# A change to a kernel

A Trainium2 kernel in raw Bass. Each change is traced through the code before it is run; then its result is given, and at the end why.

## The inputs

From the reference program:

~~~python
kernel_name = 'mk_decoder_preln_d1_seqx_r4_e86fe8'
~~~

The reference program's inputs, by name, type and shape:

~~~text
x: float32 [16, 256, 512]
fside_S2_0: float32 [256]
ctx_2048: float32 [16, 256, 512]
L0_attn_w_qkv: float32 [1536, 512]
L0_attn_w_proj: float32 [512, 512]
L0_xattn_k: float32 [32, 512]
L0_ffn_gate_w: float32 [512, 1536]
L0_ffn_up_w: float32 [512, 1536]
L0_ffn_down_w: float32 [1536, 512]
L0_ffn_gate_scale: float32 [1536]
L0_ffn_up_scale: float32 [1536]
L0_ffn_down_scale: float32 [512]
~~~

## The kernel

This version passes the check below. Parts that the changes do not touch are left out, as marked.

~~~python
from contextlib import ExitStack
import concourse.bass as bass
from concourse import mybir
F32 = mybir.dt.float32
F16 = mybir.dt.float16
BF16 = mybir.dt.bfloat16
I16 = mybir.dt.int16
I32 = mybir.dt.int32
ALU = mybir.AluOpType
ACT = mybir.ActivationFunctionType
AXIS = mybir.AxisListType
P = 128
# ... lines 13 to 45 left out
def decoder_kernel(nc, x, skip, ctx_in, w_qkv, w_proj, k_turned, w_gate, w_up, w_down,
# ... lines 47 to 50 left out
    CB = C // P
    NT = N // P
    M_HEADS, M_POS = k_turned.shape[0], N // k_turned.shape[0]
    INNER = w_gate.shape[1]
    IB = INNER // P
    SCORE_SCALE = float(D) ** -0.5
    PAIRS = HEADS // 2
    HALVES = 2
    H_HEADS = HEADS // HALVES
    HP = PAIRS // HALVES
# ... lines 61 to 64 left out
    PIECE = 768
    PIECES = 2 * CB * INNER // PIECE
    NX, NPACK, NP = 8, 3, 3
    HIGH_ON_ACT = (1, 2, 3, 4, 5, 6, 7)
    with ExitStack() as ctx:
# ... lines 70 to 83 left out
        wmax = sb(ctx, "wmax", [P, 2, PIECES // 2], F32)
# ... lines 85 to 174 left out
        fnh = q("fnh", [P, GROUP, C], F16)
        fnl = q("fnl", [P, GROUP, C], F16)
        fT = q("fT", [P, CB, 2, GN], F16)
        sil = [q(f"sil{i}", [P, GN], F32) for i in range(2)]
        fu = [q(f"fu{i}", [P, GN], F32) for i in range(2)]
        fuH = q("fuH", [P, IB, GN], F16)
        fuL = [q(f"fuL{i}", [P, GN], F16) for i in range(IB - 4)]
        with ExitStack() as down_prep:
            d_raw = [sb(down_prep, f"d_raw{i}", [P, C], F32) for i in range(2)]
            d_pow = [sb(down_prep, f"d_pow{i}", [P, C], F32) for i in range(2)]
        fuL += [q(f"fuL{i}", [P, GN], F16) for i in range(IB - 4, IB)]
        yo = [q(f"yo{i}", [P, C], F32) for i in range(2)]
        x1_head = x1_dram.rearrange("(b h i) c -> h b i c", h=M_HEADS, i=M_POS)
        out_head = out.rearrange("b (h i) c -> h b i c", h=M_HEADS)
        ctx_head = ctx_in.rearrange("b (h i) c -> h b i c", h=M_HEADS)
        const_done = signal("const_done")
        C_IDENT, C_BASE, C_MASKS, C_PART1, C_ONCE = 2, 8, 13, 17, 22
        tables_in = signal("tables_in")
        x_in, x1_out, x1_last = signals("x_in", 4), signals("x1_out", NX), signals("x1_last", NT)
        wraw_in = signals("wraw_in", 4)
        vec_step, act_step, pool_step = signal("vec_step"), signal("act_step"), signal("pool_step")
        stats_done, var_done, shift_done, xn_done = signal("stats"), signal("var"), signal("shift"), signal("xn")
        xmax_done, c_done, inv_done = signal("xmax"), signal("c"), signal("inv")
        xround_done, diag_done = signal("xround"), signal("diag")
        cbc_pe, cbc_done, xqT_pe, xqT_done = signal("cbc_pe"), signal("cbc"), signal("xqT_pe"), signal("xqT")
        wsum_dve, wsum_act, wtot_pe, wscale_done = signal("wsum_dve"), signal("wsum_act"), signal("wtot_pe"), signal("wscale")
        tern_dve, tern_act, wtr_pe = signal("tern_dve"), signal("tern_act"), signal("wtr_pe")
        wT_act, wT_dve = signal("wT_act"), signal("wT_dve")
        tab_pe, tab_done = signal("tab_pe"), signal("tab")
        qk_pe, qk_scaled, qk_high, qk_low = signal("qk_pe"), signal("qk_scaled"), signal("qk_high"), signal("qk_low")
        first_low = signal("first_low")
        packed = signals("packed", NPACK)
        v_pe, v_high, v_low = signal("v_pe"), signal("v_high"), signal("v_low")
        s_pe, max_done = signal("s_pe"), signal("max")
        negmax_done, mT_pe, mT_high, mT_low = signal("negmax"), signal("mT_pe"), signal("mT_high"), signal("mT_low")
        st_pe, exp_done = signal("st_pe"), signal("exp")
        high_act, high_dve, low_done = signal("p_high_act"), signal("p_high_dve"), signal("p_low")
        pv_pe, pv_out = signal("pv_pe"), signal("pv_out")
        o_mult, omax_done, ostep_done, oscale_done = signal("o_mult"), signal("omax"), signal("ostep"), signal("oscale")
        o_sum, o_round, c2_done = signal("o_sum"), signal("o_round"), signal("c2")
        oqT_pe, oqT_done = signal("oqT_pe"), signal("oqT")
        proj_pe, x1_done = signal("proj_pe"), signal("x1")
        fw_in, fw_stored = signals("fw_in", 2), signal("fw_stored")
        fw_mask, fw_pow_done, fw_scaled, fw_added, fw_taken = (signal("fw_mask"), signal("fw_pow"), signal("fw_scaled"),
                                                               signal("fw_added"), signal("fw_taken"))
        m_xin, m_cin, m_tin = signals("m_xin", GROUP), signal("m_cin"), signal("m_tin")
        m_xrows = signals("m_xrows", 2)
        m_toep, m_var, m_rstd, m_shift, m_v = (signal("m_toep"), signal("m_var"), signal("m_rstd"),
                                               signal("m_shift"), signal("m_v"))
        m_split, m_turned, m_ojoin, m_xsum = signal("m_split"), signal("m_turned"), signal("m_ojoin"), signal("m_xsum")
        m_ctr, m_cT, m_vtr, m_vT = signal("m_ctr"), signal("m_cT"), signal("m_vtr"), signal("m_vT")
        m_kvk, m_g, m_ck, m_oc = signal("m_kvk"), signal("m_g"), signal("m_ck"), signal("m_oc")
        m_kv, m_kvp, m_kvs = signal("m_kv"), signal("m_kvp"), signal("m_kvs")
        m_own, m_sh, m_shc = signal("m_own"), signal("m_sh"), signal("m_shc")
        m_y, m_zm, m_z, m_o, m_x2 = signal("m_y"), signal("m_zm"), signal("m_z"), signal("m_o"), signal("m_x2")
        gate_up_in = signal("gate_up_in")
        d_in = signals("d_in", 2)
        d_pow_done, d_added, d_taken = signal("d_pow"), signal("d_added"), signal("d_taken")
        mx_done, mall_done, bound_done = signal("mx"), signal("mall"), signal("bound")
        f_var, f_rstd, f_shift, f_n, f_nh, f_nl = (signal("f_var"), signal("f_rstd"), signal("f_shift"),
                                                   signal("f_n"), signal("f_nh"), signal("f_nl"))
        f_turned = signal("f_turned")
# ... lines 237 to 243 stand in the diff
        NORM_AT, PROJECT_AT = -2 * PAIRS - 8 - LOAD_AHEAD, -PAIRS - 5
        PREFETCH_AT, PREFETCHED_AT = B * PAIRS - 2, B * PAIRS + PROB
        STEPS = range(PROJECT_AT, B * PAIRS + FINISH + 5)
        OUT_ROUND_AT, OUT_TURN_AT, OUT_COPY_AT, OUT_AT, X1_AT = (4, 5), (6, 7), (7, 8), (10, 11), (11, 12)
        NEXT_TURN_AT, NEXT_COPY_AT, NEXT_OUT_AT = (5, 6), (6, 7), 7
        def out_count(b, t):
            return 2 * b + t + 1 if b < B - 2 else 2 * (B - 2) + 2 * t + b - (B - 2) + 1
# ... lines 251 to 258 stand in the diff
            return n if 0 <= n < B * PAIRS else None
        def batches(t, begin, steps, first=0):
            for b in range(first, B):
                k = t - begin - b * PAIRS
                if 0 <= k < steps:
                    yield b, k
        def project_steps(t):
            for b, k in batches(t, PROJECT_AT, PAIRS + 13):
                if b > 0 or k >= PAIRS:
                    yield b, k
        def v_step(b, k, split):
            at = (FIRST_V_SPLIT_AT if split else FIRST_V_AT) if b == 0 else (V_SPLIT_AT if split else V_AT)
            return at.index(k) if k in at else None
        def halves(t):
            for use in range(max(0, t // HP - 2), t // HP + 1):
                k = t - (use + 1) * HP
                if 0 <= k < 4 and use < HALVES * B:
                    yield use, k
        MASK_AT, CLAMP_AT, FACTOR_AT, ADD_AT, TAKE_AT, STORE_AT = 2, 3, 4, 11, 12, 13
# ... lines 278 to 284 stand in the diff
            if p in HIGH_ON_ACT:
                return high_act, b * len(HIGH_ON_ACT) + HIGH_ON_ACT.index(p) + 1
            other = [i for i in range(PAIRS) if i not in HIGH_ON_ACT]
            return high_dve, b * len(other) + other.index(p) + 1
        W_ORDER = (1, 0, 2, 3)
        def wT_by_act(i, ob):
            return i == 0 or (i >= 2 and ob % 2 == 0)
        def wT_copies(i, ob, by_act):
            done = W_ORDER[:W_ORDER.index(i)]
            return (sum(wT_by_act(j, o) == by_act for j in done for o in range(WB))
                    + sum(wT_by_act(i, o) == by_act for o in range(ob + 1)))
        def w_turned(i, ob):
            return WB * W_ORDER.index(i) + ob + 1
        def low_made(n):
            on_dve = len(FIRST_LOW_ON_DVE)
            if n in FIRST_LOW_ON_DVE:
                return first_low, FIRST_LOW_ON_DVE.index(n) + 1
            return qk_low, n + 1 - (on_dve if n >= 4 else 0)
        def turning(t):
            for i, at in ((2, V_WEIGHTS_AT), (3, PROJ_WEIGHTS_AT)):
                if t in at:
                    yield i, range(2 * at.index(t), 2 * at.index(t) + 2)
        def wT_ready(w, i):
            w.wait_ge(wT_act, wT_copies(i, WB - 1, True))
            w.wait_ge(wT_dve, wT_copies(i, WB - 1, False))
        def qk_groups(s):
            return s % 2, 2 * (s // 2)
        def wait_packed(w, b):
            w.wait_ge(packed[b % NPACK], 16 * 4 * R * (b // NPACK + 1))
        def projected(w):
            w.wait_ge(xqT_pe, 2 * B)
            w.wait_ge(cbc_pe, B)
            w.wait_ge(qk_scaled, 4 * B)
            w.wait_ge(qk_high, 4 * B)
            w.wait_ge(*low_made(4 * B - 1))
            w.wait_ge(v_pe, 2 * B)
            for b in range(B - NPACK, B):
                wait_packed(w, b)
        def scored(w):
            projected(w)
            w.wait_ge(s_pe, B * PAIRS)
            w.wait_ge(st_pe, B * PAIRS)
        def x1_stored_but_two(w):
            for b in range(B - NX, B - 2):
                w.wait_ge(x1_out[b % NX], 16 * (b // NX + 1))
        def x1_stored(w, t):
            x1_stored_but_two(w)
            w.wait_ge(x1_last[t], 32)
        def part1_done(w):
            for t in range(NT):
                x1_stored(w, t)
            for h in range(2):
                w.wait_ge(m_xrows[h], 32)
            w.wait_ge(fw_stored, 16 * PIECES)
            w.wait_ge(fw_pow_done, PIECES)
            w.wait_ge(fw_taken, PIECES)
        HEAD_STEPS = 2 * LB
        GROUP_STEPS = GROUP * HEAD_STEPS
        NORM_STEPS, UNITS, UNIT_STEPS = 7, 2 * IB + 2 * GROUP, 2 * IB + 2 * GROUP + 3
        GROUP_NORM_AT = GROUP_STEPS + 2
        UNIT_AT = GROUP_NORM_AT + NORM_STEPS
        MIX_STEPS = M_HEADS * HEAD_STEPS
        ALL_STEPS = UNIT_AT + (GROUPS - 1) * GROUP_STEPS + UNIT_STEPS
# ... lines 348 to 400 left out
        def tensor_program(tensor):
# ... lines 402 to 468 left out
            def turn_max(use):
                bank = misc1.take(("mT", use), w, (mT_low, use + 1))
                w.wait_ge(negmax_done, use + 1)
                for t in range(NT):
                    made = T.transpose(bank[0:32, t * P:(t + 1) * P], negmax[use % 2][:, t, :], ident[:])
                made.then_inc(mT_pe, 1)
            def probabilities(n):
                b, p = divmod(n, PAIRS)
                use = n // HP
# ... lines 478 to 488 left out
                        scores(s_kq[:, 2 * hh + tile, :], h, tile, tile, False)
                    T.matmul(s_kq[:, 2 * hh:2 * hh + 2, :], pick[:, h % H_HEADS, :], nt[:, 0:N], start=False, stop=hh == 1)
                for hh in range(2):
                    h = 2 * p + hh
                    scores(s_kq[:, 4 + hh, :], h, 0, 1, hh == 0)
                    made = T.matmul(s_kq[:, 4 + hh, :], pick[:, h % H_HEADS, :], nt[:, P:N], start=False, stop=hh == 1)
                made.then_inc(st_pe, 1)
            def weigh(n):
                b, p = divmod(n, PAIRS)
                ph, pl, v = pH[n % NP], pL[n % 2], vHL[b % 3]
                acc = pv[:, 0:NT * 2 * (VW + D)].rearrange("p (t h w) -> p t h w", t=NT, h=2)
                w.wait_ge(*high_done(n))
                w.wait_ge(low_done, n + 1)
                w.wait_ge(v_high, 2 * b + 2)
                w.wait_ge(v_low, 2 * b + 2)
                w.wait_ge(const_done, C_ONCE)
                w.wait_ge(pv_out, n)
                for t in range(NT):
                    for hh in range(2):
                        for mt in range(t + 1):
                            block, h = 2 * hh + t if mt == t else 4 + hh, 2 * p + hh
                            T.matmul(acc[:, t, hh, :], ph[:, block, :], v[:, mt, h, :], start=mt == 0, stop=False)
                            made = T.matmul(acc[:, t, hh, :], pl[:, block, :], v[:, mt, h, :], start=False, stop=mt == t)
                made.then_inc(pv_pe, 1)
            def turn_oq(b, t):
                w.wait_ge(o_round, NT * b + t + 1)
                bank = misc1.take(("oqT", b, t), w, (oqT_done, 2 * b + t + 1))
                for cb in range(CB):
                    made = T.transpose(bank[:, cb * P:(cb + 1) * P], o_sb[:, t, cb * P:(cb + 1) * P], ident[:])
                made.then_inc(oqT_pe, 1)
            def project_out(b, t):
                bank = misc1.take(("proj", b, t), w, (x1_done, out_count(b, t)))
                w.wait_ge(oqT_done, 2 * b + t + 1)
                wT_ready(w, 3)
                for cb in range(CB):
                    made = T.matmul(bank[:], oqT[:, cb, t * P:(t + 1) * P], wprojT[:, cb, :],
                                    start=cb == 0, stop=cb == CB - 1)
                made.then_inc(proj_pe, 1)
            def turn_c(h, banks):
                bank = banks.take(("cT", h), w, (m_cT, h + 1))
                w.wait_ge(m_cin, 16 * (h + 1))
                for lb in range(LB):
                    made = T.transpose(bank[:, lb * P:(lb + 1) * P], c_sb[:, lb * P:(lb + 1) * P], ident[:])
                made.then_inc(m_ctr, 1)
            bank = misc1.take("tab", w, (tab_done, 1))
            w.wait_ge(const_done, C_BASE)
            w.wait_ge(tables_in, 48)
            T.transpose(bank[:, 0:2 * IB], rows_s[:], ident[0:2 * IB, 0:2 * IB]).then_inc(tab_pe, 1)
            weight_total(0, 4, 0)
            for j in range(2):
                turn_xq(0, j)
            turn_weights(1)
            turn_weights(0)
            spread_c(0)
            for g2 in range(4):
                multiply_qk(0, g2)
            for j in range(2):
                turn_xq(1, j)
            spread_c(1)
            for t in STEPS:
                if (n := pair(t, WEIGH)) is not None:
                    weigh(n)
                if (n := pair(t, 0)) is not None:
# ... lines 552 to 557 stand in the diff
                            turn_oq(b, OUT_TURN_AT.index(k))
                        if k in OUT_AT:
                            project_out(b, OUT_AT.index(k))
                    elif b == B - 2:
                        if k in NEXT_TURN_AT:
                            turn_oq(b, NEXT_TURN_AT.index(k))
                        if k == NEXT_OUT_AT:
                            project_out(b, 0)
                    elif k == 0:
                        turn_oq(b, 0)
                        project_out(b, 0)
                        project_out(b - 1, 1)
                        turn_oq(b, 1)
                        project_out(b, 1)
                for i, blocks in turning(t):
                    turn_weights(i, blocks)
                if t == OUT_SCALE_AT:
                    weight_total(4, 1, 1)
                for b, k in project_steps(t):
                    if k < 4:
                        multiply_qk(b, k)
                    elif (i := v_step(b, k, False)) is not None:
                        multiply_v(b, i)
                for b, k in batches(t, NORM_AT, LOAD_AHEAD + 11, 2):
                    for j in range(2):
                        if k == LOAD_AHEAD + X_TURN_AT[j]:
# ... lines 584 to 592 stand in the diff
            w.wait_ge(*misc1.freed[2])
            w.wait_ge(max_done, B * PAIRS)
            def turn_v(h):
                bank = misc2.take(("vT", h), w, (m_vT, h + 1))
                w.wait_ge(m_v, h + 1)
                for lb in range(LB):
                    made = T.transpose(bank[:, lb * P:(lb + 1) * P], v_sb[:, lb * P:(lb + 1) * P], ident[:])
                made.then_inc(m_vtr, 1)
            def prepare(h, k):
                if k == 2 and 0 < h < C_TURNED_FROM:
                    turn_c(h, misc2)
                if k == 3 and h < V_TURNED_FROM:
                    turn_v(h)
            def tap(h, d):
                return toep[h % 2][:, d * P:(d + 1) * P]
            def keys_values(h, kb, half):
                w.wait_ge(*kv_made(h, kb))
                return kv[LB * (h % 2) + kb][:, half * HB:(half + 1) * HB, :, :].rearrange("p b j i -> p (b j i)")
            def mix_shared(h, s):
                part, half = divmod(s, 2)
                w.wait_ge(m_kvs, 3 * (h - SHARED_FROM) + part + 1)
                w.wait_ge(m_zm, 2 * LB * GROUP)
                w.wait_ge(m_shc, n_shared(h, s) - 1)
                T.matmul(shared_bank[:], tap(h, (2, 0, 1)[part]),
                         (kv_sum, kv12, kv_sum)[part][:, half * HB:(half + 1) * HB, :, :].rearrange("p b j i -> p (b j i)"),
                         start=True, stop=True).then_inc(m_sh, 1)
            def mix(h, s):
                lb, half, n = row_of(h, s), s % 2, 2 * LB * h + s
                to = row_bank(n)[:]
                w.wait_ge(m_toep, h + 1)
                if h >= GROUP:
                    w.wait_ge(m_zm, n - 1)
                elif n >= 6:
                    w.wait_ge(m_zm, n - 5)
                if h < SHARED_FROM:
                    for kb in range(lb + 1):
                        made = T.matmul(to, tap(h, lb - kb), keys_values(h, kb, half), start=kb == 0, stop=kb == lb)
                elif lb == 0:
                    made = T.matmul(to, tap(h, 0), keys_values(h, 0, half), start=True, stop=True)
                elif lb == 2:
                    w.wait_ge(m_own, 2 * (h - SHARED_FROM) + 1)
                    made = T.matmul(to, toep_own[:, 0, :], keys_values(h, 1, half), start=True, stop=True)
                elif lb == 1:
                    w.wait_ge(m_own, 2 * (h - SHARED_FROM) + 2)
                    made = T.matmul(to, toep_own[:, 2, :], keys_values(h, 2, half), start=True, stop=True)
                else:
                    T.matmul(to, toep_own[:, 1, :], keys_values(h, 0, half), start=True, stop=False)
                    made = T.matmul(to, tap(h, 0), keys_values(h, 3, half), start=False, stop=True)
                made.then_inc(m_y, 1)
            def turn_back(h):
                bank = misc2.take(("o", h), w, outputs_added(h))
                w.wait_ge(m_oc, h + 1)
                for lb in range(LB):
                    made = T.transpose(bank[:, lb * P:(lb + 1) * P], oT[h % 2][:, lb, :], ident[:])
                made.then_inc(m_o, 1)
            def turn_fn(gi, cb):
                bank = misc2.take(("fT", gi, cb), w, (f_T, cb + 1))
                bb = bank[:].bitcast(F16).rearrange("p (s n) -> p s n", s=2)
                w.wait_ge(f_nh, GROUP * (gi + 1))
                w.wait_ge(f_nl, GROUP * (gi + 1))
                for part, src in ((0, fnh), (1, fnl)):
                    for t in range(GROUP):
# ... lines 655 to 707 left out
        def vector_program(vector):
            w = Waits(vector)
            chain = Chain(w, vec_step)
            def stats_in(b):
                xs, sm = x_sb[b % NX], small[b % 4]
                w.wait_ge(x_in[b % 4], 16 * (b // 4 + 1))
                if b >= 4:
                    w.wait_ge(v_low, 2 * (b - 3))
                    w.wait_ge(diag_done, b - 3)
                for t in range(NT):
                    chain.wait()
                    chain.step(V.bn_stats(stats[:, t, :], xs[:, t, :]))
                    chain.wait()
                    made = V.bn_aggr(sm[:, 2 * t:2 * t + 2], stats[:, t, :])
                    if t < NT - 1:
                        chain.step(made)
                made.then_inc(stats_done, 1)
# ... lines 725 to 745 left out
            def ternary(i):
                w.wait_ge(wscale_done, 1)
                w.wait_ge(wsum_act, 2)
                chain.step(V.tensor_scalar(wraw[i][:], wraw[i][:], ws[:, 1:2], ROUND, ALU.mult, ALU.add))
                chain.wait()
                chain.step(V.tensor_scalar(wraw[i][:], wraw[i][:], ROUND - 1.0, ROUND + 1.0, ALU.max, ALU.min))
                chain.wait()
                if i == 2:
                    w.wait_ge(wtr_pe, w_turned(0, WB - 1))
                V.tensor_scalar(tern[i % 2][:], wraw[i][:], ROUND, None, ALU.subtract).then_inc(tern_dve, 1)
# ... lines 756 to 794 left out
            def join_max(use):
                b, half = divmod(use, HALVES)
                bm, nm = blockmax[b % 2][:, half * HP:(half + 1) * HP, :], negmax[use % 2]
                w.wait_ge(const_done, C_PART1)
                w.wait_ge(max_done, HP * (use + 1))
                if use >= 2:
                    w.wait_ge(mT_pe, use - 1)
                V.tensor_reduce(out=nm[:, 1, 0:H_HEADS], in_=bm[:, :, 0:4].rearrange("p a (h m) -> p a h m", m=2),
                                op=ALU.min, axis=AXIS.X)
                V.tensor_reduce(out=nm[:, 0, 0:H_HEADS], in_=bm[:, :, 4:6].unsqueeze(3),
                                op=ALU.min, axis=AXIS.X).then_inc(negmax_done, 1)
            def low_max(use):
                nt, bank = nmT[use % 2], misc1.of["mT", use]
                w.wait_ge(mT_high, use + 1)
                V.tensor_tensor(nt[32:64, :], bank[0:32, 0:N], nt[0:32, :], ALU.subtract).then_inc(mT_low, 1)
# ... lines 810 to 850 left out
                am, step, inv, c2 = (osmall[:, NT * j:NT * (j + 1)] for j in range(4))
                rl = osmall[:, 4 * NT:4 * NT + NT * HEADS].rearrange("p (t h) -> p t h", t=NT)
                w.wait_ge(pv_out, PAIRS * B)
                chain.step(V.reciprocal(rl, raw[:, :, :, D]))
                chain.step(V.tensor_tensor(raw[:, 0, :, 0:D], raw[:, 0, :, 0:D], raw[:, 0, :, VW:VW + D], ALU.add))
                chain.wait()
                w.wait_ge(oqT_pe, 2 * b)
                w.wait_ge(ostep_done, b - 1)
                for t in range(NT):
                    if t == 1:
                        w.wait_ge(o_sum, B)
                    V.tensor_tensor(o_sb[:, t, 0:C].rearrange("p (h d) -> p h d", d=D), raw[:, t, :, 0:D],
                                    rl[:, t, :].unsqueeze(2).broadcast_to([P, HEADS, D]), ALU.mult).then_inc(o_mult, 1)
                    w.wait_ge(o_mult, b + t + 1)
                    V.tensor_reduce(out=am[:, t:t + 1], in_=o_sb[:, t, :], op=ALU.max, axis=AXIS.X,
                                    apply_absolute_value=True).then_inc(omax_done, 1)
                    if t == 0:
                        w.wait_ge(ostep_done, b + 1)
                        V.reciprocal(inv[:, 0:1], step[:, 0:1]).then_inc(oscale_done, 1)
                        w.wait_ge(c2_done, b)
                        add_out(b - 1, 0)
                w.wait_ge(ostep_done, b + 2)
                V.reciprocal(inv[:, 1:2], step[:, 1:2]).then_inc(oscale_done, 1)
                w.wait_ge(c2_done, b + 1)
                add_out(b, 0)
                add_out(b - 1, 1)
            def mask_piece(n):
                wT_ready(w, 3)
                w.wait_ge(fw_in[n % 2], 16 * (n // 2 + 1))
                if n >= 2:
                    w.wait_ge(fw_taken, n - 1)
                V.tensor_scalar(fw_pow[n % 2][:].bitcast(I32), fw_raw[n % 2][:].bitcast(I32), EXPONENT, None,
                                ALU.bitwise_and).then_inc(fw_mask, 1)
            def clamp_piece(n):
                m, at = divmod(n, PIECES // 2)
                w.wait_ge(fw_mask, n + 1)
                V.tensor_scalar(fw_pow[n % 2][:], fw_pow[n % 2][:], FP8_MIN_NORMAL, None, ALU.max, ALU.max,
                                accum_out=wmax[:, m, at:at + 1]).then_inc(fw_pow_done, 1)
            def weight_bound():
                chain.step(V.tensor_reduce(out=mx[:, 0:2], in_=wmax[:], op=ALU.max, axis=AXIS.X))
                w.wait_ge(tab_done, 1)
                chain.wait()
                V.tensor_reduce(out=mx[:, 2:4], in_=cols[:, 0:2 * IB].rearrange("p (m b) -> p m b", m=2), op=ALU.max,
                                axis=AXIS.X, apply_absolute_value=True).then_inc(mx_done, 1)
            stats_in(0)
            w.wait_ge(tab_pe, 1)
            V.tensor_copy(cols[:], misc1.of["tab"][:, 0:2 * IB]).then_inc(tab_done, 1)
            magnitude(0, WB, 0)
            max_in(0)
            magnitude(2, WB // 2, 2)
            scale_in(0)
            weight_scale(4, 3, 0, 0)
            ternary(1)
            chain.step(V.tensor_tensor(ws[:, 4:5], ws[:, 0:1], ws[:, 0:1], ALU.mult))
            chain.wait()
            V.tensor_scalar(ws[:, 4:5], ws[:, 4:5], SCORE_SCALE, None, ALU.mult).then_inc(wscale_done, 1)
            copy_weights(1)
            stats_in(1)
            chain.step(V.tensor_scalar(o_sb[:, :, C], ones[:, 0:NT], ws[:, 1:2], EPS, ALU.mult, ALU.mult))
            for g2 in range(4):
                scale_qk(0, g2)
            for g2 in FIRST_LOW_ON_DVE:
# ... lines 913 to 932 stand in the diff
                    if b < B - 1:
                        finish(b, k)
                    elif k == 0:
                        finish_last()
                for b, k in project_steps(t):
                    if 1 <= k < 5:
                        scale_qk(b, k - 1)
# ... lines 940 to 954 stand in the diff
                    clamp_piece(n)
                if t == WEIGHT_BOUND_AT:
                    weight_bound()
            scored(w)
            def prepare(h, k):
                xs, sm = x_grp[h // GROUP % 3][:, h % GROUP, :], mstat[h % 2]
                mean, var, rstd, opposite = (sm[:, 6 + j:7 + j] for j in range(4))
                if k == 0:
                    w.wait_ge(m_xin[h % GROUP], 16 * (h // GROUP + 1))
                    if h < 2:
                        w.wait_ge(m_xrows[h], 32)
                    else:
                        w.wait_ge(m_v, h - 1)
                    chain.step(V.bn_stats(sm[:, 0:6], xs))
                    chain.wait()
                    chain.step(V.bn_aggr(sm[:, 6:8], sm[:, 0:6]))
                    chain.wait()
                    V.tensor_scalar(opposite, mean, -1.0, None, ALU.mult).then_inc(m_var, 1)
                    V.tensor_scalar(rstd, var, EPS, None, ALU.add).then_inc(m_var, 1)
                if k in (4, 5) and not on_gpsimd(h):
                    lb = k - 4
                    w.wait_ge(m_cT, h + 1)
                    w.wait_ge(m_vT, h + 1)
                    if h >= 2:
                        w.wait_ge(m_y, 2 * LB * (h - 1))
                    V.tensor_tensor(
                        kv[LB * (h % 2) + lb][:],
                        vT[:, lb, :].rearrange("p (b i) -> p b i", b=B).unsqueeze(2).broadcast_to([P, B, M_POS, M_POS]),
                        cT[h % 2][:, lb, :].rearrange("p (b j) -> p b j", b=B).unsqueeze(3).broadcast_to([P, B, M_POS, M_POS]),
                        ALU.mult).then_inc(m_kv, 1)
            def sum_skip(h):
                w.wait_ge(m_kvk, h + 1)
                if h > 0:
                    w.wait_ge(m_ck, h)
                V.tensor_reduce(out=g_skip[:], in_=kv_skip[:], op=ALU.add, axis=AXIS.X).then_inc(m_g, 1)
            def weigh_sum(n):
                h, s = divmod(n, 2 * LB)
                lb, half = row_of(h, s), s % 2
                own = slice(half * HB * M_POS, (half + 1) * HB * M_POS)
                w.wait_ge(m_y, n + 1)
                w.wait_ge(m_cT, h + 1)
                bank = row_bank(n)
                y = bank[:].rearrange("p (b j i) -> p b j i", b=HB, i=M_POS)
                weight = cT[h % 2][:, lb, own].rearrange("p (b i) -> p b i", b=HB).unsqueeze(2).broadcast_to([P, HB, M_POS, M_POS])
                if h >= SHARED_FROM and lb > 0:
                    for step, part in enumerate({1: (1, 2), 2: (0, 1), 3: (0, 2)}[lb]):
                        w.wait_ge(m_shc, n_shared(h, 2 * part + half))
                        op = ALU.subtract if lb == 1 and step == 0 else ALU.add
                        chain.step(V.tensor_tensor(bank[:], shared[2 * part + half][:], bank[:], op))
                        chain.wait()
                w.wait_ge(m_z, n)
                V.tensor_tensor(z[:], y, weight, ALU.mult).then_inc(m_zm, 1)
                w.wait_ge(m_zm, n + 1)
                if h >= 2:
                    w.wait_ge(*outputs_read(h - 2))
                V.tensor_reduce(out=oT[h % 2][:, lb, own].rearrange("p (b j) -> p b j", b=HB),
                                in_=z[:], op=ALU.add, axis=AXIS.X).then_inc(m_z, 1)
            def add_mixed(h):
                xs = x_grp[h // GROUP % 3][:, h % GROUP, :]
                w.wait_ge(m_o, h + 1 - n_transfer(h + 1))
                V.tensor_tensor(xs, misc2.of["o", h][:], xs, ALU.add).then_inc(m_x2, 1)
            def fuse(gi, ib):
# ... lines 1017 to 1109 left out
        def scalar_program(scalar):
# ... lines 1111 to 1181 left out
            def high_max(use):
                w.wait_ge(mT_pe, use + 1)
                w.wait_ge(const_done, C_ONCE)
                if use >= 2:
                    w.wait_ge(st_pe, HP * (use - 1))
                S.activation(nmT[use % 2][0:32, :], misc1.of["mT", use][0:32, 0:N], ACT.Copy).then_inc(mT_high, 1)
# ... lines 1188 to 1232 left out
                b = B - 1
                osmall = osmalls[b % 2]
                am, step, inv, c2 = (osmall[:, NT * j:NT * (j + 1)] for j in range(4))
                w.wait_ge(c2_done, b - 1)
                w.wait_ge(x1_done, out_count(b - 2, 1))
                for t in range(NT):
                    w.wait_ge(omax_done, b + t + 1)
                    S.activation(step[:, t:t + 1], am[:, t:t + 1], ACT.Copy, scale=1.0 / 127.0).then_inc(ostep_done, 1)
                    w.wait_ge(oscale_done, b + t + 1)
                    S.activation(o_sb[:, t, 0:C], o_sb[:, t, 0:C], ACT.Copy, bias=ROUND, scale=inv[:, t:t + 1]).then_inc(o_round, 1)
                    if t == 0:
                        w.wait_ge(ostep_done, b + 1)
                    else:
                        copy_oqT(b, 0)
                        w.wait_ge(ostep_done, b + 2)
                    S.activation(c2[:, t:t + 1], step[:, t:t + 1], ACT.Copy, scale=ws[:, 5:6]).then_inc(c2_done, 1)
                copy_oqT(b, 1)
            def scale_piece(n):
                w.wait_ge(fw_pow_done, n + 1)
                S.activation(fw_pow[n % 2][:], fw_pow[n % 2][:], ACT.Copy, scale=FP8_STEP).then_inc(fw_scaled, 1)
            def turn_taps(h):
                w.wait_ge(m_tin, 16 * (h + 1))
                if h >= 2:
                    w.wait_ge(m_y, 2 * LB * (h - 1))
                S.activation(toep[h % 2][:], hankel[:, ::-1], ACT.Copy).then_inc(m_toep, 1)
            def copy_cT(h, banks):
                w.wait_ge(m_ctr, h + 1)
                if h >= 2:
                    w.wait_ge(m_z, 2 * LB * (h - 1))
                    w.wait_ge(m_ck, h - 1)
                S.activation(cT[h % 2][:].rearrange("p a b -> p (a b)"), banks.of["cT", h][:], ACT.Copy).then_inc(m_cT, 1)
            S.dma_start(rows_s[0:IB, :], gate_scale.rearrange("(b p) -> b p", p=P)).then_inc(tables_in, 16)
            S.dma_start(rows_s[IB:2 * IB, :], up_scale.rearrange("(b p) -> b p", p=P)).then_inc(tables_in, 16)
            S.dma_start(skips[:].rearrange("p h i -> p (h i)"), skip.rearrange("(o n) -> o n", o=1).broadcast_to([P, N])).then_inc(tables_in, 16)
            moments(0)
            normalise(0)
            magnitude(1, 0, 1)
            step_in(0)
            magnitude(2, WB // 2, 3)
            for i in range(NT):
                round_in(0, i)
            round_weights(0)
            diagonal(0)
            sign_weights(0)
            for j in range(2):
                copy_xqT(0, j)
            copy_weights(0)
            copy_c(0)
            moments(1)
            high_qk(0, 0)
            high_qk(0, 1)
            high_qk(0, 2)
            high_qk(0, 3)
            normalise(1)
            step_in(1)
            for i in range(NT):
                round_in(1, i)
            diagonal(1)
            for j in range(2):
                copy_xqT(1, j)
            copy_c(1)
            for t in STEPS:
                if (n := pair(t, WEIGHED)) is not None:
# ... lines 1296 to 1301 stand in the diff
                    high_part(n)
                for b, k in batches(t, FINISH, 14):
                    if b < B - 1:
                        finish(b, k)
                    elif k == 0:
                        finish_last()
                for b, k in project_steps(t):
                    if 2 <= k < 6:
                        high_qk(b, k - 2)
                for b, k in batches(t, NORM_AT, LOAD_AHEAD + 11, 2):
                    if k == LOAD_AHEAD + 1:
                        moments(b)
                    if k == LOAD_AHEAD + 3:
                        normalise(b)
                    if k == LOAD_AHEAD + 5:
                        step_in(b)
                    for i in range(NT):
                        if k == LOAD_AHEAD + X_ROUND_AT[i]:
                            round_in(b, i)
                    if k == LOAD_AHEAD + 8:
                        diagonal(b)
                    for j in range(2):
                        if k == LOAD_AHEAD + X_COPY_AT[j]:
# ... lines 1325 to 1333 stand in the diff
                if (n := piece(t, FACTOR_AT)) is not None:
                    scale_piece(n)
                if t == PREFETCHED_AT:
                    projected(w)
                    turn_taps(0)
                    copy_cT(0, misc1)
            scored(w)
            def prepare(h, k):
                if k == 0 and h > 0:
                    turn_taps(h)
                if k == (2 if h < V_TURNED_FROM else 1):
                    xs, sm = x_grp[h // GROUP % 3][:, h % GROUP, :], mstat[h % 2]
                    w.wait_ge(m_shift, h + 1)
                    if h < V_TURNED_FROM:
                        w.wait_ge(m_vtr, h)
                    else:
                        w.wait_ge(m_vT, h)
                    if n_transfer(h - 2) > 0:
                        w.wait_ge(m_xsum, n_transfer(h - 2))
                    S.activation(v_sb[:], xs, ACT.Identity, bias=sm[:, 9:10], scale=sm[:, 8:9]).then_inc(m_v, 1)
                if k == 2:
                    if h >= V_TURNED_FROM:
                        split_v(h)
                    if h >= C_TURNED_FROM:
                        join_c(h)
                    elif h > 0:
                        copy_cT(h, misc2)
                if k == 3 and h >= V_TURNED_FROM:
                    join_v(h)
                elif k == 3:
                    w.wait_ge(m_vtr, h + 1)
                    if h > 0:
                        w.wait_ge(m_kv, kv_counts(h)[0])
                        w.wait_ge(m_kvp, kv_counts(h)[1])
                    S.activation(vT[:].rearrange("p a b -> p (a b)"), misc2.of["vT", h][:], ACT.Copy).then_inc(m_vT, 1)
            def split(what, h, src):
                w.wait_ge(m_turned, 16 * (n_planes(what, h) - 1))
                S.activation(planes[:], words(src).rearrange("p n s -> p s n"), ACT.Copy).then_inc(m_split, 1)
            def join(dst, turned_to):
                return S.activation(words(dst), turned_to.bitcast(I16).rearrange("p (s n) -> p n s", s=2), ACT.Copy)
            def split_c(h):
                w.wait_ge(m_cin, 16 * (h + 1))
                split("c", h, c_sb[:])
            def split_v(h):
                w.wait_ge(m_v, h + 1)
                split("v", h, v_sb[:])
            def split_o(h):
                w.wait_ge(m_oc, h + 1)
                split("o", h, oT[h % 2][:].rearrange("p a b -> p (a b)"))
            def join_v(h):
                w.wait_ge(m_turned, 16 * n_planes("v", h))
                w.wait_ge(m_kv, kv_counts(h)[0])
                w.wait_ge(m_kvp, kv_counts(h)[1])
                join(vT[:].rearrange("p a b -> p (a b)"), v_sb[:]).then_inc(m_vT, 1)
            def join_c(h):
                w.wait_ge(m_turned, 16 * n_planes("c", h))
                w.wait_ge(m_z, 2 * LB * (h - 1))
                w.wait_ge(m_ck, h - 1)
                join(cT[h % 2][:].rearrange("p a b -> p (a b)"), c_sb[:]).then_inc(m_cT, 1)
            def join_o(h):
                w.wait_ge(m_turned, 16 * n_planes("o", h))
                w.wait_ge(m_vT, min(h + 3, M_HEADS))
# ... lines 1396 to 1463 left out
        def gpsimd_program(gpsimd):
# ... lines 1465 to 1537 left out
            for t in STEPS:
# ... lines 1539 to 1545 left out
                for b, k in batches(t, NORM_AT, LOAD_AHEAD + 11, 2):
                    if k == LOAD_AHEAD + 2:
# ... lines 1548 to 1685 left out
        def sync_program(sync):
# ... lines 1687 to 1712 left out
            def load_piece(n):
                if n >= PIECES:
                    return
                m, at = divmod(n, PIECES // 2)
# ... lines 1717 to 1721 left out
            def store_piece(n):
                m, at = divmod(n, PIECES // 2)
# ... lines 1724 to 1745 left out
            for t in STEPS:
# ... lines 1747 to 1752 left out
                for b, k in batches(t, NORM_AT, LOAD_AHEAD + 11, 4):
                    if k == 0:
                        load_x(b)
                if t == LOAD_PIECES_AT:
# ... lines 1757 to 1879 left out
~~~

## The check

Each version is built for the chip and then run in the instruction-level simulator with its race detector on. The run must end, and the outputs must be finite and agree with the reference within bounds. A version can fail by a data race, a semaphore race, a deadlock, NaN or inf, wrong values, a read of memory that it has not written, or a refusal by the build. The simulator fills memory that was never written with NaN and refuses most reads of bytes that still belong to an earlier tile.

## Change 1, to the kernel above

~~~diff
--- before.py
+++ after.py
@@ -237,7 +237,7 @@
         f_tr, f_T, f_gu, f_silu, f_fuse = signal("f_tr"), signal("f_T"), signal("f_gu"), signal("f_silu"), signal("f_fuse")
         f_fh, f_fl, f_down, f_y, f_out = signal("f_fh"), signal("f_fl"), signal("f_down"), signal("f_y"), signal("f_out")
         f_stored = signals("f_stored", 2)
-        PROB = HP + 4
+        PROB = HP + 2
         EXP, HIGH, LOW, WEIGH, WEIGHED = (PROB + i for i in (1, 2, 3, 4, 5))
         FINISH = WEIGHED + PAIRS
         LOAD_AHEAD = 3
@@ -251,8 +251,8 @@
         X_ROUND_AT, X_TURN_AT, X_COPY_AT = (6, 7), (8, 9), (9, 10)
         V_AT, V_SPLIT_AT = (13, 15), (14, 16)
         FIRST_V_AT, FIRST_V_SPLIT_AT = (17, 19), (18, 20)
-        V_WEIGHTS_AT, PROJ_WEIGHTS_AT, LOAD_PIECES_AT = (-1, 0), (1, 2), 3
-        OUT_SCALE_AT, OUT_SIGN_AT = -1, 0
+        V_WEIGHTS_AT, PROJ_WEIGHTS_AT, LOAD_PIECES_AT = (1, 2), (3, 5), 6
+        OUT_SCALE_AT, OUT_SIGN_AT = -1, 1
         FIRST_LOW_ON_DVE = (2, 3)
         def pair(t, lag):
             n = t - lag
@@ -278,7 +278,7 @@
         WEIGHT_BOUND_AT, REDUCE_AT = (PIECES - 1) * PAIRS + CLAMP_AT + 1, (B - 1) * PAIRS + FINISH + 1
         def piece(t, at):
             n, k = divmod(t - at, PAIRS)
-            return n if k == (0 if n else 4) and 0 <= n < PIECES else None
+            return n if k == (0 if n else 6) and 0 <= n < PIECES else None
         wq8 = wq8_dram.rearrange("m n p c -> m (n p c)").rearrange("m (n p c) -> m n p c", p=P, c=PIECE)
         def high_done(n):
             b, p = divmod(n, PAIRS)
@@ -552,6 +552,9 @@
                     row_max(n)
                 if (n := pair(t, PROB)) is not None:
                     probabilities(n)
+                for use, k in halves(t):
+                    if k == 0:
+                        turn_max(use)
                 for b, k in batches(t, FINISH, 14):
                     if b < B - 2:
                         if k in OUT_TURN_AT:
@@ -584,9 +587,6 @@
                             turn_xq(b, j)
                     if k == LOAD_AHEAD + 9:
                         spread_c(b)
-                for use, k in halves(t):
-                    if k == 1:
-                        turn_max(use)
                 if t == PREFETCHED_AT:
                     turn_c(0, misc1)
             misc2.freed[:] = misc1.freed[:2]
@@ -913,20 +913,22 @@
                 low_first(g2)
             max_in(1)
             scale_in(1)
+            stats_in(2)
             magnitude(3, WB, 4)
-            ternary(2)
             for t in STEPS:
                 if (n := pair(t, 1)) is not None:
                     take_max(n)
+                for use, k in halves(t):
+                    if k == 0:
+                        join_max(use)
                 for i, blocks in turning(t - 1):
                     copy_weights(i, blocks)
+                if t == OUT_SCALE_AT:
+                    ternary(2)
                 if t == OUT_SCALE_AT + 1:
                     weight_scale(1, 1, 2, 1)
                     w.wait_ge(wscale_done, 3)
                     chain.step(V.tensor_tensor(ws[:, 5:6], ws[:, 0:1], ws[:, 2:3], ALU.mult))
-                for use, k in halves(t):
-                    if k == 3:
-                        low_max(use)
                 if (n := pair(t, HIGH)) is not None and n % PAIRS not in HIGH_ON_ACT:
                     high_part(n)
                 for b, k in batches(t, FINISH, 14):
@@ -940,15 +942,15 @@
                     if (i := v_step(b, k, True)) is not None:
                         split_v(b, i)
                 for b, k in batches(t, NORM_AT, LOAD_AHEAD + 11, 2):
-                    if k == LOAD_AHEAD:
+                    if k == LOAD_AHEAD and b > 2:
                         stats_in(b)
                     elif k == LOAD_AHEAD + 4:
                         max_in(b)
                     elif k == LOAD_AHEAD + 5:
                         scale_in(b)
                 for use, k in halves(t):
-                    if k == 0:
-                        join_max(use)
+                    if k == 1:
+                        low_max(use)
                 if (n := piece(t, MASK_AT)) is not None:
                     mask_piece(n)
                 if (n := piece(t, CLAMP_AT)) is not None:
@@ -1296,6 +1298,9 @@
                     weighed(n)
                 if (n := pair(t, EXP)) is not None:
                     exponentials(n)
+                for use, k in halves(t):
+                    if k == 1:
+                        high_max(use)
                 for i, blocks in turning(t - 1):
                     copy_weights(i, blocks)
                 if (n := pair(t, HIGH)) is not None and n % PAIRS in HIGH_ON_ACT:
@@ -1325,9 +1330,6 @@
                             copy_xqT(b, j)
                     if k == LOAD_AHEAD + 10:
                         copy_c(b)
-                for use, k in halves(t):
-                    if k == 2:
-                        high_max(use)
                 if t == OUT_SIGN_AT:
                     round_weights(3)
                     sign_weights(3)
~~~

### Trace

1. Hunks in order.
   - `PROB` falls from `HP + 4` to `HP + 2`; `EXP`..`WEIGHED`, `FINISH`, `PREFETCHED_AT` and the end of `STEPS` move with it.
   - `V_WEIGHTS_AT`, `PROJ_WEIGHTS_AT`, `LOAD_PIECES_AT`, `OUT_SIGN_AT` move later (weights in `tern`, `wraw`, misc1 banks).
   - `piece`: the first piece has k = 6 instead of 4 (`fw_*`).
   - Tensor: `turn_max` moves from k = 1 at the end of a step to k = 0 after `probabilities` (misc1 take, `negmax`, `mT_pe`).
   - Vector: `stats_in(2)` goes before the loop; `ternary(2)` goes to step -1; `join_max` moves up within k = 0; `low_max` moves from k = 3 to k = 1.
   - Scalar: `high_max` moves from k = 2 to k = 1, after `exponentials`.

2. Sizes. `HIGH_ON_ACT` ends at 7 and `b * len(HIGH_ON_ACT)` counts per batch, which suggests PAIRS = 8 and HP = 4; the line that sets HEADS is left out. Then PROB = 6, EXP 7, HIGH 8, LOW 9, WEIGH 10, WEIGHED 11, FINISH 19, PROJECT_AT -13, NORM_AT -27.

3. Does the maximum chain still precede its consumer? For use u, k = 0 is step 4u+4.
   - Vector: `take_max(4u+3)` runs in that step through `pair(t, 1)`, then `join_max(u)` waits `max_done, HP * (use + 1)`. All increments it needs are issued earlier on the same queue. The wait, not queue order, covers the read of `blockmax`.
   - Tensor: `turn_max(u)` in the same step waits `negmax_done, use + 1`.
   - Step 4u+5: scalar `high_max` waits `mT_pe, use + 1`; vector `low_max` waits `mT_high, use + 1`.
   - Step 4u+6: `probabilities(4u)`. Its opening lines are left out, but the producer of `mT_low` stands one step earlier in program order.
   For u = 0 the steps are 4, 5, 6. For the last, u = 2B-1, they are 8B, 8B+1, 8B+2. A step to spare remains, so no wait looks forward.

4. Could a buffer be overwritten earlier now? `negmax[use % 2]`: `join_max` waits `mT_pe, use - 1`, so the transposes of use-2 are complete. `nmT[use % 2]`: `high_max` waits `st_pe, HP * (use - 1)`, which is all pairs of use-2; the last of them, n = 4u-5, runs at step 4u+1, before 4u+5. `low_max` writes rows 32-63 after `mT_high`, so the same wait covers it. Both rings stay guarded by waits that the diff leaves in the functions.

5. PSUM bank of `turn_max`: scalar and vector both read `misc1.of["mT", use]`. The Trainium skill's PSUM page says that two engines on one bank and quadrant at once collide, reads included. `low_max` waits `mT_high`, so its read follows the activation's completion, and the bank's release is `(mT_low, use + 1)`, the last reader. No overlap.

6. Do the two moved calls on scalar and vector form a cycle within one step? At step 4u+5 vector's `low_max` stands near the end and needs scalar's `high_max` of the same step. Scalar has only `weighed` and `exponentials` before it; `exponentials(n)` is at PROB+1 and `weighed(n)` at WEIGH+1, each a step after its tensor producer. Tensor at 4u+4 needs vector's `join_max` there, which follows only `take_max`, whose scores come from step 4u+3. No edge returns.

7. Does the changed order of takes starve misc1? `misc1.freed[2]` and `freed[:2]` indicate three banks. Steady order by t mod 8, counting `multiply_v` and `multiply_qk` as takers too: max and v and xq at 0; oq0, xq1, cbc at 1; oq1, v at 2; qk at 3; max and qk at 4; proj and qk at 5 and at 6. Each take needs the release of the take three before it.
   - oq0 at 1 needs the step-0 maximum, released by `low_max` at 1; vector there needs only tensor work of step 0.
   - cbc at 1 needs xq0, copied by scalar at 1 (`X_COPY_AT` 9).
   - oq1 at 2 needs oq0, copied at 2.
   - proj at 5 needs the qk of step 3, scaled by vector at 4; the maximum at 8 needs the qk of step 5, scaled at 6.
   Each release needs tensor only up to the step before it or work already issued.

8. The start is denser. Step 1 takes w2 blocks 0 and 1, xq1, cbc. The fourth needs block 0, copied by scalar at step 2 through `turning(t - 1)`. Is scalar able to reach step 2? Its step 1 holds `copy_xqT` of a step-0 turn, `moments(3)` on the statistics of vector's step 0, then `round_weights(3)` and `sign_weights(3)`, bodies left out; the scale of these two comes from vector's step 0, their `tern[1]` from weight 1, turned before the loop. It reaches step 2, where no pair or half is due first. The old `PROJ_WEIGHTS_AT = (1, 2)` had equally many takes there.
   Step 3 takes three (two weight blocks and qk), step 4 the maximum, v and qk, step 5 three; the first of step 5 needs the maximum, freed by `low_max` at 5, and the second needs v, split at 5. That closes.

9. Weights. `ternary(2)` at step -1 waits `wtr_pe, w_turned(0, WB - 1)`, reached by `turn_weights(1)` and `turn_weights(0)` before the loop. Its product is turned at 1 and 2, copied at 2 and 3, and first used by `multiply_v(0, 0)` at t = -13+17 = 4. `tern_dve` still counts weight 1, then 2. `weight_scale(1, 1, 2, 1)` still follows at step 0. Weight 3 is signed at 1 and turned at 3 and 5: `at.index` gives blocks 0-1, then 2-3; copies fall at 4 and 6.

10. v of batch 0 is split at steps 5 and 7; `weigh(0)` is at 10 and waits `v_high` and `v_low`. Fine with the shorter PROB. Later batches split at 8b+1 and 8b+3, before 8b+10.

11. Pieces: n = 0 masks at 8, clamps at 9, is scaled at 10, added at 17, taken at 18, stored at 19. n = 1 masks at 10, takes at 20. n = 2 masks at 18 and waits `fw_taken, 1`, now from the same step. Vector's mask stands late in its step, and the taker depends on scaling at 10 and adding at 17; the taker's body is left out, but no printed line makes it wait on vector work after that mask. `mask_piece(0)` has `wT_ready(w, 3)`, met by copies at 6. `load_piece`'s waits are left out.

12. `stats_in(2)`: `x_in[2]` needs 16; sync's loop loads only from batch 4, so batch 2 comes from its start. `b >= 4` is false. Is `stats` free? `max_in(1)` just before needs batch 1 normalised, hence its last `bn_aggr`. The loop skips b = 2 with `b > 2`, so `stats_done` still counts once per batch in order, and `moments(2)` at step -7 comes later.

13. Tail: `turn_c(0, misc1)` and `copy_cT` are at 8B+6, `finish_last` at 8B+11; both keep their distance. `projected(w)` needs v work at 8B-6. `finish_last` needs `pv_out, PAIRS * B`, made at 8B+10.

14. Weighing: all moved reads keep their completion waits, and the moved producers of steps 3 and 9 precede their consumers. The riskiest new access is `low_max` reading the bank and `nmT` in the same step as `high_max`; `w.wait_ge(mT_high, use + 1)` closes it. What remains is a possible deadlock through unseen bodies, such as the taker of step 18. The forecast is a pass.

Verdict before the run: it passes the check (chance of passing: 85 in 100).

### Result

The version passed the check. It also gave the right result on a Trainium2 chip.

## Why change 1 passed

A near version deadlocked:

~~~text
DeadlockException: Deadlock detected!
simulate(): machine quiescent with 54 timeline(s) still parked — deadlock:
  core 0 I-10117: parked on SemWait { wait: SyncWait { sync_type: semaphore, id: 143, ant_name: Some("wT_act"), wait_mode: sem_ge_imm, wait_value: Some(8), wait_reg: None }, receive_overhead_ns: 11 }
  core 0 I-14869: parked on SemWait { wait: SyncWait { sync_type: semaphore, id: 164, ant_name: Some("st_pe"), wait_mode: sem_ge_imm, wait_value: Some(2), wait_reg: None }, receive_overhead_ns: 8 }
[cut]
~~~

From that version to this one:

~~~diff
--- before.py
+++ after.py
@@ -252,5 +252,5 @@
         V_AT, V_SPLIT_AT = (13, 15), (14, 16)
         FIRST_V_AT, FIRST_V_SPLIT_AT = (17, 19), (18, 20)
-        V_WEIGHTS_AT, PROJ_WEIGHTS_AT, LOAD_PIECES_AT = (1, 2), (5, 7), 9
+        V_WEIGHTS_AT, PROJ_WEIGHTS_AT, LOAD_PIECES_AT = (1, 2), (3, 5), 6
         OUT_SCALE_AT, OUT_SIGN_AT = -1, 1
         FIRST_LOW_ON_DVE = (2, 3)
@@ -279,5 +279,5 @@
         def piece(t, at):
             n, k = divmod(t - at, PAIRS)
-            return n if k == (0 if n else 4) and 0 <= n < PIECES else None
+            return n if k == (0 if n else 6) and 0 <= n < PIECES else None
         wq8 = wq8_dram.rearrange("m n p c -> m (n p c)").rearrange("m (n p c) -> m n p c", p=P, c=PIECE)
         def high_done(n):
~~~

The easiest place to break is `mask_piece(0)` on vector. It begins with `wT_ready(w, 3)`, and vector itself makes some of the copies that this waits for. With PAIRS = 8, `n if k == (0 if n else 6)` puts it at step 2 + 6 = 8. `PROJ_WEIGHTS_AT` (3, 5) and `turning(t - 1)` put the copies of weight 3 at 4 and 6, earlier on that queue.

The near version had (5, 7) and a first k of 4. The mask stood at step 6 and the last copies at step 8. Block 3 is vector's own copy, so vector would have waited for work behind itself in its queue.

The message fits. With WB = 4, `wT_copies(3, WB - 1, True)` is 0 + 4 + 2 + 2 = 8, the parked `wT_act` value, and scalar copies block 2 only at step 8. The parked `st_pe` 2 is likely `exponentials(1)`, which is at step 8 on scalar ahead of that copy. Its body, and what held tensor back, are left out.

The old kernel was protected by (1, 2): copies at 2 and 3, mask at 6. The rule comes from the code: an in-order program must not wait for its own later increment.

The trace in hindsight. Step 11 decided the point the near run tests: "n = 0 masks at 8" and "met by copies at 6" both recount, as do the copies at 4 and 6 in step 9. The trace settled this in a sentence and named `low_max` as the riskiest access instead; its wait there does close. Steps 7 and 8 rest on the left-out pool and on which functions take banks, step 11 on the left-out taker and `load_piece`, and step 12 on the left-out `max_in` and first loads. The result settles the deadlock doubt over the taker at step 18 for this version.

To carry over. When the steps of a software-pipelined schedule are retimed, recompute for each wait the step of its last increment, including increments made by the waiting engine itself, and check that they come earlier on that queue.
